# A change to a kernel

A Trainium2 kernel in Tile for eight cores. Each change is traced through the code before it is run; then its result is given, and at the end why.

## The inputs

From the reference program:

~~~python
kernel_name = 'mk_xattn_seq_d2_seqx_r4_04096b'
~~~

The reference program's inputs, by name, type and shape, before any split over the cores:

~~~text
x: bfloat16 [32, 112, 320]
ctx_2048: bfloat16 [32, 375, 512]
fside_S_0: bfloat16 [112]
L0_xattn_Wq: bfloat16 [320, 320]
L0_xattn_Wk: bfloat16 [320, 512]
L0_xattn_Wv: bfloat16 [320, 512]
L0_xattn_Wk_ip: bfloat16 [320, 512]
L0_xattn_Wv_ip: bfloat16 [320, 512]
L0_xattn_Wo: bfloat16 [320, 320]
L0_xattn_bo: bfloat16 [320]
L1_xattn_W_q: bfloat16 [320, 320]
L1_xattn_W_k: bfloat16 [512, 320]
L1_xattn_W_v: bfloat16 [512, 320]
L1_xattn_W_k_ip: bfloat16 [512, 320]
L1_xattn_W_v_ip: bfloat16 [512, 320]
L1_xattn_W_out: bfloat16 [320, 320]
L1_xattn_b_out: bfloat16 [320]
~~~

## The kernel

This version passes the check below. Parts that the changes do not touch are left out, as marked.

~~~python
import ml_dtypes
import numpy as np
from concourse import mybir
import concourse.bass as bass
F32 = mybir.dt.float32
BF = mybir.dt.bfloat16
AF = mybir.ActivationFunctionType
ALU = mybir.AluOpType
AX = mybir.AxisListType
I32 = mybir.dt.int32
SH = ("core_a", "core_b", "hbm")
NB, S, C, T, E, H = 4, 112, 320, 375, 512, 20
# ... lines 13 to 18 stand in the diff
LIM0 = (4.0 * 60.0) ** 2
LIM1 = (4.0 * 37.0) ** 2
RK0, RX, RV0, RWO, RL1 = 7500.0, 4900.0, 9500.0, 17500.0, 21000.0
# ... lines 22 to 27 stand in the diff
C1 = 8.0 * float(np.log(2.0))
Z1 = 256.0
def input_shard_spec():
    return {"x": (SH, None, None), "ctx_2048": (SH, None, None)}
def _tables():
    p = np.arange(128)
    k = p % 32
    ident = np.eye(128)
    bones = (p[:, None] // 16 == p[None, :] // 16)
    ipm = [((k >= 16 + 4 * b) & (k < 20 + 4 * b)) * 1.0 for b in range(NB)]
    def strip(cols):
        t = np.zeros((128, 72))
        for c, v in cols.items():
# ... lines 41 to 51 left out
    fx = np.zeros((2 + NB, 128, 32))
    fx[0, :, 8], fx[0, :, 9:] = mt, (1 - mt)[:, None]
    fx[1, :, 9:] = 1.0
    for b in range(NB):
        fx[2 + b, :, 4:] = ipm[b][:, None]
    tb = np.concatenate([ident, bones] + ss + [s0, s1, s4] + list(fx), 1).astype(np.float32).astype(ml_dtypes.bfloat16)
# ... lines 58 to 61 left out
def kernel(tc, ins, outs):
# ... lines 63 to 67 left out
    cx = ins["ctx_2048"][:, :, :].rearrange("b t c -> (b t) c")
    xf = ins["x"][:, :, :].rearrange("b t c -> (b t) c")
    pools = []
    def pool(name, bufs=1, psum=False):
        cm = tc.psum_pool(name=name, bufs=bufs) if psum else tc.sbuf_pool(name=name, bufs=bufs)
        pools.append(cm)
# ... lines 74 to 78 left out
    vp = pool("vp", 2)
    pp = pool("pp", 16)
    kp0 = pool("kp0", 2)
    prp = pool("prp", 6)
# ... lines 83 to 85 left out
    def ct(shape, dt, name):
        return cst.tile(shape, dt, name=name)
# ... lines 88 to 101 left out
    ctxT = ct([128, 4, 1536], BF, "ctxT")
    ctxE = ct([128, 4, 16], BF, "ctxE")
    nc.gpsimd.memset(ctxT[:, :, 1500:1536], 0.0)
# ... lines 105 to 107 left out
    e0, e1, e2, e3 = [pair_tile(f"e{i}") for i in range(4)]
    WkT, WkiT, WvT, WviT = e0[:, 0], e0[:, 1], e1[:, 1], e1[:, 0]
    sp, ac = nc.sync, nc.scalar
    xT = ct([128, 3, 448], BF, "xT")
    WqT = ct([128, 3, C], BF, "WqT")
    x_n = ct([S, NB, C], BF, "x_n")
# ... lines 114 to 116 left out
    def wT(t, src):
        sp.dma_start_transpose(t, src[:, :])
    def ctx_piece(a, b):
        sp.dma_start_transpose(ctxT[:, :, a:b], cx[a:b, :])
# ... lines 121 to 125 left out
    wT(WkT, ins["L0_xattn_Wk"])
    ctx_piece(0, 384)
    ac.dma_start(out=x_n[:], in_=ins["x"][:, :, :].rearrange("b s c -> s b c"))
    rows320(ac, wq_n, ins["L0_xattn_Wq"])
    ac.dma_start(out=tf[:], in_=tf_d[:, :])
    wT(WkiT, ins["L0_xattn_Wk_ip"])
    sp.dma_start(out=tb[:, 128:], in_=tb_d[:, 128:])
    wT(WvT, ins["L0_xattn_Wv"])
    wT(WviT, ins["L0_xattn_Wv_ip"])
# ... lines 135 to 137 left out
    sp.dma_start_transpose(ctxE[:], cx[1484:1500, :])
    nc.vector.tensor_copy(ctxT[:, :, 1488:1500], ctxE[:, :, 4:16])
    rows320(sp, wo_n, ins["L0_xattn_Wo"])
    for i in range(3):
        sp.dma_start(out=bo[:, i:i + 1], in_=ins["L0_xattn_bo"][OFF[i]:OFF[i] + 128].unsqueeze(1))
    Wki1 = wload(e2[:, 0], ins["L1_xattn_W_k_ip"])
# ... lines 144 to 152 stand in the diff
        sp.dma_start(
            out=Wout[32 * j:32 * j + 16, :, :],
            in_=ins["L1_xattn_W_out"][:, :].rearrange("(g j d) c -> j d g c", j=4, d=16)[j])
    bout = ct([128, C], BF, "bout")
    nc.gpsimd.memset(bout[:], 0.0)
    sp.dma_start(out=bout[0:1, :], in_=ins["L1_xattn_b_out"][:].unsqueeze(0))
    mbc = ct([128, S], BF, "mbc")
    sp.dma_start(out=mbc[:], in_=ins["fside_S_0"][:].unsqueeze(0).broadcast_to([128, S]))
    zeros = ct([128, 512], BF, "zeros")
# ... lines 162 to 167 stand in the diff
    nc.gpsimd.memset(U[:, :, :, TXT1:TXT1 + 1], Z1)
    Gip = ct([128, NB, 3, 4], BF, "Gip")
    xTb = ct([128, 3, 448], BF, "xTb")
    x1T = ct([128, 3, 448], BF, "x1T")
    WoT = ct([128, 5, C], BF, "WoT")
    q2 = [ct([128, 3, NB, 2, S], BF, f"q2_{l}") for l in range(2)]
    thr = [ct([128, NB, 3], F32, f"thr{l}") for l in range(2)]
    qmx = [ct([128, NB, 3], F32, f"qmx{l}") for l in range(2)]
    res = ct([S, NB, C], BF, "res")
    def gen():
        return pgen.tile([128, 512], F32, name="gen")
    cnt = [0]
    def evac(o, i, eng=None):
        if eng is None:
            cnt[0] += 1
            eng = "a" if cnt[0] % 2 else "v"
        if eng == "a":
# ... lines 185 to 197 stand in the diff
            for kc in range(4):
                nc.tensor.matmul(g[:, t0:t1], W[:, kc, OFF[mc]:OFF[mc] + 128], ctxT[:, kc, b * T + t0:b * T + t1],
                                 start=kc == 0, stop=kc == 3)
        nc.vector.tensor_copy(dst[:, mc, 0:T], g[:, 0:T])
    def vproj(W, b, tk):
        g = gen()
        for kc in range(4):
            a = b * T + tk * 128
            nc.tensor.matmul(g[:, 0:C], ctxT[:, kc, a:a + 128], W[:, kc, :], start=kc == 0, stop=kc == 3)
        return g[:, 0:C].rearrange("p (h d) -> p h d", h=H)
    def lim_a(l, b, K):
        m = wk.tile([128, 3], F32, name="mabs")
        nc.vector.tensor_reduce(m[:], K[:, :, 0:T + l], AX.X, ALU.max, apply_absolute_value=True)
        m2 = wk.tile([128, 4], BF, name="m2")
        nc.vector.tensor_tensor(m2[:, 0:3], m[:], m[:], ALU.mult)
        return m2
    def lim_b(l, b, m2):
        g = gen()
        nc.tensor.matmul(g[:, 0:3], bones, m2[:, 0:3], start=True, stop=True)
        r = thr[l][:, b, :]
        nc.vector.tensor_scalar(r, g[:, 0:3], (1.0 / LIM0, 1.0 / LIM1)[l], 1e-20, ALU.mult, ALU.add)
        nc.vector.reciprocal(r, r)
    def q_a(l, b, W, src):
        g = gen()
        for kcs in ((0, 1), (2,)):
# ... lines 223 to 229 stand in the diff
        nc.scalar.activation(sq[:], gq, AF.Square)
        qs = wk.tile([128, 3, 2, S], BF, name="qs")
        for e in range(2):
            nc.scalar.activation(qs[:, :, e, :], gq.rearrange("p (m s) -> p m s", m=3), AF.Copy, scale=tf[:, e:e + 1])
        return sq, qs
    def q_b(l, b, sq, qs):
        qn = gen()
        nc.tensor.matmul(qn[:, 0:3 * S], bones, sq[:], start=True, stop=True)
        qv = qn[:, 0:3 * S].rearrange("p (m s) -> p m s", m=3)
        gt = wk.tile([128, 3, S], BF, name="gt")
        nc.vector.tensor_tensor(gt[:], qv, thr[l][:, b, :].unsqueeze(2).broadcast_to([128, 3, S]), ALU.is_le)
# ... lines 241 to 247 stand in the diff
            self.l = l
        def pair(self, b, blks, K):
            ps = psc.tile([128, 2, 512], F32, name="ps")
# ... lines 251 to 257 stand in the diff
                                     K[lo:lo + 32, mc, tk * 128:(tk + 1) * 128],
                                     q2[self.l][lo:lo + 32, mc, b, :, :], start=True, stop=True)
            src = ps[:, :, 0:224 * n].rearrange("p r (s q) -> p s r q", s=n)
            if self.l:
                nc.scalar.activation(p[:, 0:n], src, AF.Exp, scale=0.25, bias=mC1[:])
            else:
                nc.scalar.activation(p[:, 0:n], src, AF.Exp, scale=0.25)
            return [(k, (p, s)) for s, k in enumerate(blks)]
    mC1 = ct([128, 1], F32, "mC1")
    nc.gpsimd.memset(mC1[:], -C1)
    def pv(acc, c0, blocks, rows, stat, first=None, **kw):
        for tk in range(3):
            p, s = blocks[tk]
            n = rows[tk]
            for j in range(4):
                st = tk == 0 if first is None else (first and tk == 0)
                nc.tensor.matmul(acc[32 * j:32 * j + 32, c0:c0 + S], stat(tk, j)[0:n],
                                 p[0:n, s, j // 2, (j % 2) * S:(j % 2 + 1) * S], start=st, stop=tk == 2,
                                 tile_position=(0, 32 * j), skip_group_check=first is not None)
# ... lines 277 to 280 left out
    def spread_mul(i, F, dst, other, g0, g1):
        n = (g1 - g0) * S
        gx = gen()
        for g in range(g0, g1):
            spread(i, F, g, gx[:, (g - g0) * S:(g - g0 + 1) * S])
        nc.vector.tensor_tensor(dst[:, g0:g1, :], gx[:, 0:n].rearrange("p (g s) -> p g s", s=S), other[:, g0:g1, :], ALU.mult)
    def rsqrt(x, out, name):
        shp = list(x.shape)
# ... lines 289 to 297 left out
    for cc in range(3):
        nc.gpsimd.tensor_copy(wo_e[:, cc], wo_n[:, cc].rearrange("p (h d) -> p h d", h=H).unsqueeze(2).broadcast_to([128, H, 2, 16]))
    A_, D_, P_ = "act", "dve", "pool"
    class Step:
        def __init__(self, f, pe, posts, deps, due, gen=0, ps=0, take=(), give=(), mode="m"):
            self.mode = mode
            self.f, self.pe, self.posts, self.deps, self.due = f, pe, posts, list(deps), due
            self.use = [("gen", gen), ("ps", ps)]
            self.take, self.give = take, give
            self.done = None
    steps = []
    def add(f, pe, posts=(), deps=(), due=0.0, **kw):
        st = Step(f, pe, list(posts), deps, due, **kw)
        steps.append(st)
        return st
    def at(t):
        st = Step(None, 0, [], [], 0)
        st.done = t
        return st
    SEQ = [(0, 0), (0, 1), (0, 2), (2, 0), (2, 1), (2, 2), (1, 0), (1, 1), (1, 2), (3, 0), (3, 1), (3, 2),
           (4, 0), (4, 1), (4, 2)]
    def score_of(i):
        return sorted({k // 2 for k in range(3 * i, 3 * i + 3)})
    RDY = {"k0": at(RK0), "x": at(RX), "v0": at(RV0), "wo": at(RWO), "l1": at(RL1), "ctx": [at(t) for t in RC]}
    def proj0(b, due, st):
        c = [RDY["ctx"][b]]
        def k(mc):
# ... lines 325 to 331 stand in the diff
                nc.gpsimd.memset(st["V"][:], 0.0)
                nc.scalar.activation(st["V"][:, 0, :, 0:16], vproj(WvT, b, 0), AF.Copy, scale=tf[:, 2:3])
            elif i == 1:
                nc.scalar.activation(st["V"][:, 0, :, 16:32], vproj(WviT, b, 0), AF.Copy, scale=tf[:, 3:4])
            else:
                nc.scalar.activation(st["V"][:, i - 1, :, 16:32], vproj(WviT, b, i - 1), AF.Copy)
# ... lines 338 to 344 stand in the diff
        st["q"] = add(lambda: q_b(0, b, st["sq"], st["qs"]), 180, [(D_, 440), (D_, 440), (D_, 420)], [lb, qa], due - 2000, gen=1, give=("sq",))
        st["k"] = ks
        st["v"] = []
        for i in range(4):
            st["v"].append(add(lambda i=i: v(i), 660, [(A_, 420)], c + [RDY["v0"]] + st["v"][:1], due - 1500 + 1000 * i, gen=1, take=("vp",) if i == 0 else ()))
    def att0(b, due, st, prev):
        d = {}
        q, V = st["q"], st["v"]
        def s(i):
            d.update(sc0.pair(b, SEQ[2 * i:2 * i + 2], st["K"]))
        def v(i):
            if i == 0:
                st["A"] = pacc.tile([128, 512], F32, name="accA")
                st["B"] = pacc.tile([128, 512], F32, name="accB")
                st["pvs"] = wk.tile([128, 5, S], BF, name="pvs")
            g = GO[i]
            blk = [d[g, tk] for tk in range(3)]
            pv(st["B"], S, blk, ROWS0, lambda tk, j: fixed(min(tk, 1)) if i == 4 else strip(min(tk, 1), 2 * i), first=i == 0)
            if i == 4:
                pv(st["B"], 0, blk, ROWS0, lambda tk, j: st["V"][:, tk, 4 * g + j, :], first=False)
            else:
                pv(st["A"], i * S, blk, ROWS0, lambda tk, j: st["V"][:, tk, 4 * g + j, :])
        def e1():
            st["F"] = wk.tile([128, S], BF, name="F")
            with nc.allow_low_precision(reason="matmul operand"):
                nc.vector.reciprocal(st["F"][:], st["B"][:, S:2 * S])
            st["o0"] = wk.tile([128, 5, S], BF, name="o0")
        def e1b():
            nc.scalar.activation(st["pvs"][:, 0:4, :], st["A"][:, 0:4 * S].rearrange("p (g s) -> p g s", s=S), AF.Copy)
            nc.scalar.activation(st["pvs"][:, 4, :], st["B"][:, 0:S], AF.Copy)
        def e3():
            gx = gen()
            for cc in range(3):
                for i in range(5):
                    nc.tensor.matmul(gx[:, cc * S:(cc + 1) * S], WoT[:, GO[i], OFF[cc]:OFF[cc] + 128], st["o0"][:, i, :],
                                     start=i == 0, stop=i == 4)
            nc.vector.tensor_tensor(x1T[:, :, b * S:(b + 1) * S], gx[:, 0:3 * S].rearrange("p (c s) -> p c s", c=3),
                                    xTb[:, :, b * S:(b + 1) * S], ALU.add)
        S_, V_ = [], []
        for i in range(8):
            S_.append(add(lambda i=i: s(i), 230, [(A_, 830 if i < 7 else 480)], [q], due + 1200 * i, ps=1, take=("pp",), mode="s",
                          give=("kp0",) if i == 7 else ()))
        for i in range(5):
            V_.append(add(lambda i=i: v(i), 350, [], [S_[k] for k in score_of(i)] + V + V_[-1:], due + 3600 * i * 0.667 + 3000,
                          mode="v", take=("acc",) if i == 0 else (), give=("vp",) + ("pp",) * 8 if i == 4 else ()))
        e = due + 14000
        f0 = add(e1, 0, [(D_, 850)], [V_[4]], e, take=("ep0",))
        f1 = add(e1b, 0, [(A_, 430), (A_, 170)], [V_[4]], e, give=("acc",))
        f2 = [add(lambda g0=g0, g1=g1: spread_mul(0, st["F"], st["o0"], st["pvs"], g0, g1), 58 * (g1 - g0), [(D_, 130 * (g1 - g0))], [f0, f1], e + 1500, gen=1, mode="t")
              for g0, g1 in ((0, 4), (4, 5))]
        st["x1"] = add(e3, 950, [(D_, 450)], f2 + [wo_step, xb_step], e + 2000, gen=1, give=("ep0",))
    def x_prep(h, c):
        t = pgen.tile([128, 1024], BF, name="gen")
        for b in range(2):
            nc.tensor.transpose(t[:, b * S:(b + 1) * S], x_n[:, 2 * h + b, OFF[c]:OFF[c] + 128], ident[0:S, 0:S])
        evac(xT[:, c, 2 * h * S:2 * (h + 1) * S], t[:, 0:2 * S])
    def wq_prep(c):
        t = pgen.tile([128, 1024], BF, name="gen")
        for r in range(3):
            nc.tensor.transpose(t[:, 128 * r:128 * r + 128], wq_n[:, r, OFF[c]:OFF[c] + 128], ident)
# ... lines 405 to 408 left out
    def wo_prep():
        for g in range(5):
            t = pgen.tile([128, 1024], BF, name="gen")
            for cc in range(3):
                nc.tensor.transpose(t[:, cc * 128:cc * 128 + 128], wo_e[:, cc, 4 * g:4 * g + 4].rearrange("p h u d -> p (h u d)"), ident)
            evac(WoT[:, g, :], t[:, 0:C])
    ctxS = ct([128, 4, 4, 32], BF, "ctxS")
    Vip = ct([128, C + 16], BF, "Vip")
    rn = ct([128, NB * 4], F32, "rn")
# ... lines 418 to 422 left out
    sc0, sc1 = Scores(0), Scores(1)
# ... lines 424 to 427 left out
    def rn_prep():
        sqS = wk.tile([128, 4, NB, 4], BF, name="sqS")
        ipc = ctxT[:, :, 0:1500].rearrange("p k (b t) -> p k b t", b=NB)[:, :, :, TXT1:T]
        nc.vector.tensor_tensor(sqS[:], ipc, ipc, ALU.mult)
        gn = gen()
        for kc in range(4):
            nc.tensor.matmul(gn[:, 0:16], ones128[:], sqS[:, kc].rearrange("p b t -> p (b t)"), start=kc == 0, stop=kc == 3)
# ... lines 435 to 439 left out
    def ctxS_prep():
        nc.gpsimd.memset(ctxS[:], 0.0)
        nc.gpsimd.memset(Vip[:, C:C + 16], 0.0)
        for kc in range(4):
            src = ctxT[:, kc, 0:1500].rearrange("p (b t) -> p b t", b=NB)[:, :, TXT1:T].unsqueeze(1).broadcast_to([128, 4, NB, 4])
            nc.gpsimd.tensor_copy(ctxS[:, kc, :, 16:32].rearrange("p j (b t) -> p j b t", b=NB), src)
    def vip_prep():
        g = gen()
        for kc in range(4):
            nc.tensor.matmul(g[:, 0:C], ctxS[:, kc].rearrange("p j c -> p (j c)"), Wvi1[:, kc, :], start=kc == 0, stop=kc == 3)
        nc.scalar.activation(Vip[:, 0:C], g[:, 0:C], AF.Copy)
# ... lines 451 to 461 stand in the diff
            g = gen()
            a = b * T + k * 128
            n = T - k * 128
            for kc in range(4):
                nc.tensor.matmul(g[:, 0:n], ctxT[:, kc, a:a + 128], ctxT[:, kc, a:a + n], start=kc == 0, stop=kc == 3)
            m = ROWS1[k]
            nc.vector.tensor_copy(U[:, b, k, k * 128:k * 128 + m], g[:, 0:m])
            nc.vector.tensor_copy(Gip[:, b, k, :], g[:, n - 4:n])
            if k < 2:
# ... lines 471 to 477 stand in the diff
        st["q"] = add(lambda: q_b(1, b, st["sq"], st["qs"]), 180, [(D_, 440), (D_, 440), (D_, 420)], [lb, qa], due - 2500, gen=1, give=("sq",))
        st["v"] = [add(lambda i=i: nc.scalar.activation(V1[:, b, i, :, 0:16], vproj(Wv1, b, i), AF.Copy), 660, [(A_, 420)], c, due - 4000 + 300 * i, gen=1)
                   for i in range(3)]
        st["u"] = [add(lambda k=k: gram(k), 2.05 * (T - 128 * k), [(D_, 200), (D_, 330 - 130 * k), (P_, 400)], c + [rn_step], due - 3500 + 300 * k, gen=1)
                   for k in range(3)]
    def att1(b, due, st, last):
        d = {}
        pr = {}
        def s(i):
            d.update(sc1.pair(b, SEQ[2 * i:2 * i + 2], KT1[:, :, b]))
        def v(i):
            if i == 0:
                st["A"] = pacc.tile([128, 512], F32, name="accA")
                st["B"] = pacc.tile([128, 512], F32, name="accB")
                st["pvs"] = wk.tile([128, 5, S], BF, name="pvs")
            g = GO[i]
            blk = [d[g, tk] for tk in range(3)]
            if i == 4:
                pv(st["B"], 0, blk, ROWS1, lambda tk, j: V1[:, b, tk, 4 * g + j, :], first=False)
            else:
                pv(st["A"], i * S, blk, ROWS1, lambda tk, j: V1[:, b, tk, 4 * g + j, :])
        def u(i, m):
            g = GO[i]
            n = ROWSU[m]
            up = gen()
            for k in range(m + 1):
                p, sl = d[g, k]
                kn = ROWS1[k]
                nc.tensor.matmul(up[0:n, 0:448], U[0:kn, b, k, m * 128:m * 128 + n],
                                 p[0:kn, sl].rearrange("p r q -> p (r q)"), start=k == 0, stop=k == m)
            p, sl = d[g, m]
            t = prp.tile([128, 1, 2, 224], BF, name="pr")
            nc.vector.tensor_tensor(t[0:n, 0], up[0:n, 0:448].rearrange("p (r q) -> p r q", r=2), p[0:n, sl], ALU.mult)
            pr[i, m] = (t, 0)
        def n(i):
            pv(st["B"], 2 * S, [pr[i, m] for m in range(3)], ROWSU, lambda tk, j: strip(8 if tk == 2 else 3, 8 + i), first=i == 0)
            t = pr[i, 2][0]
            for j in range(4):
                nc.tensor.matmul(st["B"][32 * j:32 * j + 32, S:2 * S], strip(2, i)[0:ROWSU[2]], t[0:ROWSU[2], 0, j // 2, (j % 2) * S:(j % 2 + 1) * S],
                                 start=False, stop=True, tile_position=(0, 32 * j), skip_group_check=True)
        def e1():
# ... lines 519 to 522 left out
            rsqrt(zz[:], st["F"][:], "zr")
            for nm in ("ob", "fu", "pe", "pm", "nu", "o1"):
                st[nm] = wk.tile([128, 5, S], BF, name=nm)
        def e1b():
            nc.scalar.activation(st["pvs"][:, 0:4, :], st["A"][:, 0:4 * S].rearrange("p (g s) -> p g s", s=S), AF.Copy)
            nc.scalar.activation(st["pvs"][:, 4, :], st["B"][:, 0:S], AF.Copy)
# ... lines 529 to 535 stand in the diff
                                     q2[1][lo:lo + 32, mc, b, j % 2, :], start=True, stop=True, tile_position=(lo, 32 * j))
            w = (i1 - i0) * S
            nc.vector.scalar_tensor_tensor(st["fu"][:, i0:i1, :].rearrange("p g s -> p (g s)"), gx[:, 0:w], tf[:, 5 + b:6 + b],
                                           st["ob"][:, i0:i1, :].rearrange("p g s -> p (g s)"), ALU.mult, ALU.add)
            nc.scalar.activation(st["pe"][:, i0:i1, :], st["fu"][:, i0:i1, :], AF.Exp, scale=tf[:, 9 + b:10 + b])
            nc.vector.scalar_tensor_tensor(st["pm"][:, i0:i1, :], st["pe"][:, i0:i1, :], tf[:, 9 + b:10 + b],
# ... lines 542 to 547 left out
                    nc.tensor.matmul(z4[32 * j:32 * j + 32, 0:S], w[32 * j:32 * j + 32], st["pe"][32 * j:32 * j + 32, g, :],
                                     start=g == 0, stop=g == 4, tile_position=(32 * j, 32 * j))
            st["F4"] = wk.tile([128, S], BF, name="F4")
            with nc.allow_low_precision(reason="matmul operand"):
                nc.vector.reciprocal(st["F4"][:], z4[:, 0:S])
        def e5(g0, g1):
            gi = gen()
            for g in range(g0, g1):
                for j in range(4):
                    h = 4 * GO[g] + j
                    nc.tensor.matmul(gi[32 * j:32 * j + 32, (g - g0) * S:(g - g0 + 1) * S], Vip[32 * j:32 * j + 32, 16 * h:16 * h + 32],
                                     st["pm"][32 * j:32 * j + 32, g, :], start=True, stop=True, tile_position=(32 * j, 32 * j))
            w = (g1 - g0) * S
            nc.scalar.activation(st["nu"][:, g0:g1, :], gi[:, 0:w].rearrange("p (g s) -> p g s", s=S), AF.Copy)
        def e5b(g0, g1):
            spread_mul(2, st["F4"], st["o1"], st["nu"], g0, g1)
            if not last:
                nc.vector.tensor_tensor(st["o1"][:, g0:g1, :], st["o1"][:, g0:g1, :], st["ob"][:, g0:g1, :], ALU.add)
        def e6a():
            st["go"] = gen()
            for kc in range(3):
                w = 64 if kc == 2 else 128
                nc.tensor.matmul(st["go"][0:S, kc * 128:kc * 128 + w], x1T[:, kc, b * S:(b + 1) * S], ident[:, 128 - w:128],
                                 start=kc == 0, stop=False, skip_group_check=True)
            nc.tensor.matmul(st["go"][0:S, 0:C], one_row[:], bout[:], start=False, stop=False, skip_group_check=True)
            for g in range(5 if last else 0):
                nc.tensor.matmul(st["go"][0:S, 0:C], st["ob"][:, g, :], Wout[:, GO[g], :], start=False, stop=False, skip_group_check=True)
        def e6b():
            ov = st["go"][0:S, 0:C]
            for g in range(5):
                nc.tensor.matmul(ov, st["o1"][:, g, :], Wout[:, GO[g], :], start=False, stop=g == 4, skip_group_check=True)
            nc.scalar.activation(res[:, b, :], ov, AF.Copy)
        S_, V_, N_ = [], [], []
        for i in range(8):
            S_.append(add(lambda i=i: s(i), 230, [(A_, 830 if i < 7 else 480)], [st["q"]], due + 1900 * i, ps=1, take=("pp",), mode="s"))
        for i in range(5):
            sc = [S_[k] for k in score_of(i)]
# ... lines 585 to 591 stand in the diff
        f2 = [add(lambda g0=g0, g1=g1: spread_mul(1, st["F"], st["ob"], st["pvs"], g0, g1), 58 * (g1 - g0), [(D_, 130 * (g1 - g0))], [f0, f1], e + 1000, gen=1, mode="t")
              for g0, g1 in G2]
        f3 = [add(lambda i0=i0, i1=i1: e3(i0, i1), 60 * (i1 - i0), [(D_, 70 + 117 * (i1 - i0)), (A_, 190 + 95 * (i1 - i0)), (D_, 70 + 117 * (i1 - i0))], f2, e + 2000, gen=1, mode="t")
              for i0, i1 in ((0, 2), (2, 5))]
        f4 = add(e4, 290, [(D_, 850)], f3, e + 3000, gen=1, mode="t")
        f5 = [add(lambda g0=g0, g1=g1: e5(g0, g1), 58 * (g1 - g0), [(A_, 100 + 95 * (g1 - g0))], f3 + [vip_step], e + 3100, gen=1, mode="t") for g0, g1 in G2]
        f6 = [add(lambda g0=g0, g1=g1: e5b(g0, g1), 58 * (g1 - g0), [(D_, (130 if last else 200) * (g1 - g0) + (0 if last else 60))], f5 + [f4], e + 4000, gen=1, mode="t")
              for g0, g1 in G2]
        f7 = add(e6a, 1350 if last else 520, [], f2, e + 3200 if last else e + 5500, take=("go",))
        st["out"] = add(e6b, 830, [(A_, 330)], f6 + [f7], e + 6000, give=("ep1", "go"))
# ... lines 602 to 604 left out
    def flags():
        fl = wk.tile([128, 2, NB, 3], F32, name="fl")
# ... lines 607 to 616 left out
    def flags_send():
        with tc.collective(replica_groups=[list(range(8))], shared_outs=[allf[:]], sems=1) as cc:
            (recv,) = cc.sems
            cc.remote_dma_broadcast_einops(allf[:], myf[:], remote_sem=recv, repeat="R p f -> S p R f")
            cc.wait_inc(recv, 16, acquire=[allf[:]])
        fr = wk.tile([1, 1], F32, name="fs")
        nc.vector.tensor_reduce(fr[:], allf[:].rearrange("p r f -> p (r f)"), AX.X, ALU.max)
        nc.vector.tensor_copy(flag_i[:], fr[:])
    wo_step = add(wo_prep, 1100, [(A_, 400), (D_, 400)], [RDY["wo"]], DUE0[0] + 9000, gen=2)
# ... lines 626 to 631 stand in the diff
    xb_step = add(xb_prep, 0, [(P_, 4200)], x_steps[0] + x_steps[1] + [RDY["wo"]], DUE0[0] + 6500)
    vip_step = add(vip_prep, 660, [(A_, 420)], [cs_step, RDY["l1"]], DUE1[0] + 8000, gen=1)
    s0 = [{} for _ in range(NB)]
    s1 = [{} for _ in range(NB)]
    for b in range(NB):
        proj0(b, DUE0[b], s0[b])
        att0(b, DUE0[b], s0[b], None)
    for b in range(NB):
        proj1(b, DUE1[b], s1[b], s0[b])
        att1(b, DUE1[b], s1[b], b == NB - 1)
    add(flags, 60, [(D_, 700)], [s0[b]["q"] for b in range(NB)] + [s1[b]["q"] for b in range(NB)], DUE1[3] + 9000, gen=1)
# ... lines 643 to 661 stand in the diff
                key = (max(r, clk["pe"] + SLACK), st.due - (STICK if st.mode == mode else LEAVE if mode != "m" and st.mode != "m" else 0) * (st.pe > 0))
                if best is None or key < best[0]:
# ... lines 664 to 670 stand in the diff
                t += 109 if st.mode != mode else 0
                mode = st.mode
            if st.pe:
                clk["pe"] = t
            for t_ in st.take:
                tok[t_].remove(min(tok[t_]))
            for e, c in st.posts:
                t = max(t + 110, clk[e]) + c
                clk[e] = t
            st.done = t
            for k, n in st.use:
                for _ in range(n):
                    bank[k].remove(min(bank[k]))
# ... lines 684 to 689 stand in the diff
        for st in plan(steps):
            st.f()
    every = [shr.tile([S, 8, C], BF, name=f"every{b}", tag=f"e{b}") for b in range(NB)]
    def send(src, b):
        with tc.collective(replica_groups=[list(range(8))], shared_outs=[every[b][:]], sems=1) as cc:
            (recv,) = cc.sems
            cc.remote_dma_broadcast_einops(every[b][:], src[:, b, :], remote_sem=recv, repeat="R p f -> S p R f")
            cc.wait_inc(recv, 16, acquire=[every[b][:]])
        nc.sync.dma_start(out=out[:, :, :].rearrange("(r b) s c -> b s r c", b=NB)[b], in_=every[b][:])
    flags_send()
    for b in range(NB):
# ... lines 701 to 704 left out
    with tc.If(flag > 0):
        exact_path(tc, ins, send, tb_d, tf_d)
    for cm in reversed(pools[:2]):
        cm.__exit__(None, None, None)
def exact_path(tc, ins, send, tb_d, tf_d):
    nc = tc.nc
    pools = []
    def pool(name, bufs=1, psum=False):
        cm = tc.psum_pool(name=name, bufs=bufs) if psum else tc.sbuf_pool(name=name, bufs=bufs)
        pools.append(cm)
# ... lines 715 to 718 left out
    def ct(shape, name, dt=BF):
        return cst.tile(shape, dt, name="x_" + name)
    def wt(shape, name, dt=BF):
        return wk.tile(shape, dt, name="x_" + name)
    def bank(name="x_g", dt=F32):
# ... lines 724 to 729 left out
    nc.sync.dma_start(out=mask[:], in_=ins["fside_S_0"][:].unsqueeze(1))
# ... lines 731 to 738 left out
    def transposed(dst, src, r, c):
        for kr, m in chunks(r):
            for kc, n in chunks(c):
                t = bank("x_t", BF)
                nc.tensor.transpose(t[0:n, 0:m], src[0:m, kr, kc * 128:kc * 128 + n], ident[0:m, 0:m])
                nc.vector.tensor_copy(dst[0:n, kc, kr * 128:kr * 128 + m], t[0:n, 0:m])
        return dst
    def w_t(name):
        r, c = ins[name].shape
        nat = wk.tile([128, 3, E], BF, name="x_nat")
        load(nat[:, :, 0:c], ins[name], r)
        return transposed(ct([128, (c + 127) // 128, r], name), nat, r, c)
    def w_n(name):
        r, c = ins[name].shape
        return load(ct([128, (r + 127) // 128, c], name), ins[name], r)
    def row(name):
        t = ct([1, C], name)
        nc.sync.dma_start(out=t[:], in_=ins[name][:].unsqueeze(0))
# ... lines 757 to 761 left out
    res = ct([S, NB, C], "res")
# ... lines 763 to 766 left out
    def head(W, act, h, n, t0, t1, name):
        g = bank()
        mm(g[0:16, 0:t1 - t0], lambda k, m: W[0:m, k, 16 * h:16 * h + 16], lambda k, m: act[0:m, k, t0:t1], n)
        o = wt([16, T], name)
        nc.vector.tensor_copy(o[:, 0:t1 - t0], g[0:16, 0:t1 - t0])
        return o[:, 0:t1 - t0]
    def natural(W, actT, t0, t1, name):
        o = wt([128, 3, C], name)
        for k, m in chunks(t1 - t0):
            g = bank()
            mm(g[0:m, 0:C], lambda kc, mc: actT[0:mc, kc, t0 + 128 * k:t0 + 128 * k + m], lambda kc, mc: W[0:mc, kc, :], E)
            nc.vector.tensor_copy(o[0:m, k, :], g[0:m, 0:C])
        return o
    def softmax(s, n, scale):
# ... lines 781 to 783 left out
        e = wt([S, T], "e", F32)
# ... lines 785 to 790 left out
    def finish_layer(o, W, bias, resid, dst):
        ob = wt([128, 1, C], "ob")
        nc.vector.tensor_copy(ob[0:S, 0], o)
        oT = transposed(wt([128, 3, S], "oT"), ob, S, C)
        g = bank()
        for k, m in chunks(C):
            nc.tensor.matmul(g[0:S, 0:C], oT[0:m, k, :], W[0:m, k, :], start=k == 0, stop=False)
        nc.tensor.matmul(g[0:S, 0:C], ones[:], bias[:], start=False, stop=True)
        nc.vector.tensor_tensor(dst, g[0:S, 0:C], resid, ALU.add)
    for b in range(NB):
        xn = wt([128, 1, C], "xn")
        nc.sync.dma_start(out=xn[0:S, 0, :], in_=ins["x"][b, :, :])
        cn = wt([128, 3, E], "cn")
        load(cn, ins["ctx_2048"][b, :, :], T)
        cT = transposed(wt([128, 4, T], "cT"), cn, T, E)
        xT = transposed(wt([128, 3, S], "xT"), xn, S, C)
        sets = ((0, TXT0, "k", natural(W0["v"], cT, 0, TXT0, "va")), (TXT0, T, "k_ip", natural(W0["v_ip"], cT, TXT0, T, "vb")))
        o = bank("x_o")
        for h in range(H):
            q = head(W0["q"], xT, h, C, 0, S, "q")
            pts = []
            for t0, t1, kn, V in sets:
                k = head(W0[kn], cT, h, E, t0, t1, "k")
                g = bank()
                nc.tensor.matmul(g[0:S, 0:t1 - t0], q, k, start=True, stop=True)
                _, pT = softmax(g[0:S, 0:t1 - t0], t1 - t0, 0.25)
                pts += [(pT[0:m, c, :], V[0:m, c, 16 * h:16 * h + 16]) for c, m in chunks(t1 - t0)]
            for i, (p, V) in enumerate(pts):
# ... lines 819 to 822 left out
        V = natural(W1["v"], cT, 0, TXT1, "va")
        Vi = natural(W1["v_ip"], cT, TXT1, T, "vb")
        ipn = wt([128, 1, E], "ipn")
        nc.sync.dma_start(out=ipn[0:4, 0, :], in_=ins["ctx_2048"][b, TXT1:T, :])
        sq = wt([S, E], "sq", F32)
        n2 = wt([S, 1], "n2", F32)
        nc.scalar.activation(sq[0:4], ipn[0:4, 0], AF.Square, accum_out=n2[0:4])
# ... lines 830 to 835 left out
        for c, m in chunks(TXT1):
            g = bank()
            mm(g[0:m, 0:4], lambda kc, mc: cT[0:mc, kc, 128 * c:128 * c + m], lambda kc, mc: ipT[0:mc, kc, :], E)
            nc.vector.tensor_copy(G[0:m, c, :], g[0:m, 0:4])
        o = bank("x_o")
        for h in range(H):
            q = head(W1["q"], xT, h, C, 0, S, "q")
            k = head(W1["k"], cT, h, E, 0, TXT1, "k")
            ki = head(W1["k_ip"], cT, h, E, TXT1, T, "ki")
            g = bank()
            nc.tensor.matmul(g[0:S, 0:TXT1], q, k, start=True, stop=True)
            _, pT = softmax(g[0:S, 0:TXT1], TXT1, 0.25)
            qs = bank()
            mm(qs[0:S, 0:E], lambda c, m: pT[0:m, c, :], lambda c, m: cn[0:m, c, :], TXT1)
            sq = wt([S, E], "sq", F32)
            n2 = wt([S, 1], "n2", F32)
            nc.scalar.activation(sq[:], qs[0:S, 0:E], AF.Square, accum_out=n2[:])
# ... lines 853 to 857 left out
            mm(g[0:S, 0:4], lambda c, m: pT[0:m, c, :], lambda c, m: G[0:m, c, :], TXT1)
# ... lines 859 to 866 left out
            pts = [(pT[0:m, c, :], V[0:m, c, 16 * h:16 * h + 16]) for c, m in chunks(TXT1)] + [(piT[0:4, 0, :], Vi[0:4, 0, 16 * h:16 * h + 16])]
            for i, (p, v) in enumerate(pts):
                nc.tensor.matmul(o[0:S, 16 * h:16 * h + 16], p, v, start=i == 0, stop=i == len(pts) - 1)
        finish_layer(o[0:S, 0:C], W1["out"], bias[1], x1[0:S, 0, :], res[:, b, :])
    for b in range(NB):
# ... lines 872 to 874 left out
~~~

## The check

Each version is built for the chip and then run in the instruction-level simulator with its race detector on. The run must end, and the outputs must be finite and agree with the reference within bounds. A version can fail by a data race, a semaphore race, a deadlock, NaN or inf, wrong values, a read of memory that it has not written, or a refusal by the build. The simulator fills memory that was never written with NaN and refuses most reads of bytes that still belong to an earlier tile. Tile gives a tile its slot at its first write; tiles of one tag take their slots in the order in which the code first writes them, while other ready work may be reordered; a deadlock over slots is found when the kernel is built. The race detector takes semaphore waits and drains, with what follows from them, as order. Queue order serves between TensorE's matmuls and transposes, except in the row-tile case below; on another engine it does not order a compute instruction's write after an earlier compute instruction's read, whatever the distance. It also counts as data races, when nothing orders them, two engines on one PSUM bank and 32-partition quadrant, reads included; two matmuls from different row tiles of one tiling mode into one bank and quadrant; and two Pool instructions in which different Q7 cores both read or both write the same 16 partitions, the cores being counted from each operand's start partition. A wait on an engine's compute instruction covers its earlier compute instructions. Most reads of SBUF or PSUM bytes last written under another tensor's name are refused, padding included.

## Change 1, to the kernel above

~~~diff
--- before.py
+++ after.py
@@ -13,6 +13,7 @@
 TXT0, TXT1 = 77, 371
 KP = 400
 OFF = (0, 128, 192)
+OFFQ = (OFF, (0, 128, 256))
 ROWS0 = (128, 128, 119)
 ROWS1 = (128, 128, 115)
 ROWSU = (128, 128, 116)
@@ -22,6 +23,7 @@
 RC = (5800.0, 12800.0, 14300.0, 16500.0)
 DUE0 = (19300.0, 28600.0, 69600.0, 99700.0)
 DUE1 = (53500.0, 74900.0, 111000.0, 125600.0)
+EOFF = (20000.0, 20000.0, 20000.0, 20000.0)
 SLACK = 65.0
 STICK = 1350.0
 LEAVE = 920.0
@@ -144,9 +146,10 @@
     Wk1 = wload(e2[:, 1], ins["L1_xattn_W_k"])
     Wv1 = wload(e3[:, 0], ins["L1_xattn_W_v"])
     Wvi1 = wload(e3[:, 1], ins["L1_xattn_W_v_ip"])
-    Wq1 = ct([128, 3, C], BF, "Wq1")
-    sp.dma_start(out=Wq1[:, 0:2, :], in_=ins["L1_xattn_W_q"][0:256, :].rearrange("(k p) c -> p k c", p=128))
-    sp.dma_start(out=Wq1[:, 2, :], in_=ins["L1_xattn_W_q"][192:320, :])
+    Wq1 = ct([128, 3, C + 64], BF, "Wq1")
+    nc.gpsimd.memset(Wq1[:, :, C:C + 64], 0.0)
+    sp.dma_start(out=Wq1[:, 0:2, 0:C], in_=ins["L1_xattn_W_q"][0:256, :].rearrange("(k p) c -> p k c", p=128))
+    sp.dma_start(out=Wq1[:, 2, 0:C], in_=ins["L1_xattn_W_q"][192:320, :])
     Wout = ct([128, 5, C], BF, "Wout")
     nc.gpsimd.memset(Wout[:], 0.0)
     for j in range(4):
@@ -162,6 +165,8 @@
     nc.vector.memset(zeros[:], 0.0)
     KT1 = ct([128, 3, NB, KP], BF, "KT1")
     nc.gpsimd.memset(KT1[:, :, :, TXT1:KP], 0.0)
+    nc.gpsimd.memset(KT1[64:128, 2], 0.0)
+    Wk01 = ct([128, 2, 4, 128], BF, "Wk01")
     V1 = ct([128, NB, 3, H, 32], BF, "V1")
     nc.gpsimd.memset(V1[:, :, :, :, 16:32], 0.0)
     U = ct([128, NB, 3, TXT1 + 1], BF, "U")
@@ -185,13 +190,20 @@
             nc.scalar.activation(o, i, AF.Copy)
         else:
             nc.vector.tensor_copy(o, i)
-    def kproj(dst, W, b, t0, t1, mc):
+    def kproj1(b, mc):
         g = gen()
-        n = t1 - t0
+        m = 64 if mc == 2 else 128
         for kc in range(4):
-            nc.tensor.matmul(g[:, 0:n], W[:, kc, OFF[mc]:OFF[mc] + 128], ctxT[:, kc, b * T + t0:b * T + t1],
+            nc.tensor.matmul(g[0:m, 0:TXT1], Wk1[:, kc, 128 * mc:128 * mc + m], ctxT[:, kc, b * T:b * T + TXT1],
                              start=kc == 0, stop=kc == 3)
-        nc.vector.tensor_copy(dst[:, mc, t0:t1], g[:, 0:n])
+        nc.vector.tensor_copy(KT1[0:m, mc, b, 0:TXT1], g[0:m, 0:TXT1])
+    def kproj01(dst, b):
+        g = gen()
+        for t0, t1, i in ((0, TXT0, 0), (TXT0, T, 1)):
+            for kc in range(4):
+                nc.tensor.matmul(g[:, t0:t1], Wk01[:, i, kc, :], ctxT[:, kc, b * T + t0:b * T + t1], start=kc == 0, stop=kc == 3)
+        nc.vector.tensor_copy(dst[64:128, 2, 0:T], g[64:128, 0:T])
+        nc.vector.tensor_copy(KT1[0:64, 2, b, 0:TXT1], g[0:64, 0:TXT1])
     def kproj0(dst, b, mc):
         g = gen()
         for t0, t1, W in ((0, TXT0, WkT), (TXT0, T, WkiT)):
@@ -223,7 +235,7 @@
             for mc in range(3):
                 for kc in kcs:
                     lo = 64 if kc == 2 else 0
-                    nc.tensor.matmul(g[:, mc * S:(mc + 1) * S], W[lo:128, kc, OFF[mc]:OFF[mc] + 128],
+                    nc.tensor.matmul(g[:, mc * S:(mc + 1) * S], W[lo:128, kc, OFFQ[l][mc]:OFFQ[l][mc] + 128],
                                      src[lo:128, kc, b * S:(b + 1) * S], start=mc == 0 and kc == 0, stop=kc == 2, skip_group_check=True)
         gq = g[:, 0:3 * S]
         sq = wk.tile([128, 3 * S], BF, name="sq")
@@ -241,7 +253,7 @@
         nc.vector.tensor_tensor(q2[l][:, :, b], qs[:], gt[:].unsqueeze(2).broadcast_to([128, 3, 2, S]), ALU.mult)
         nc.vector.tensor_reduce(qmx[l][:, b, :], qv, AX.X, ALU.max)
     G_MC = (0, 0, 1, 1, 2)
-    G_R = (0, 2, 0, 2, 2)
+    G_R = ((0, 2, 0, 2, 2), (0, 2, 0, 2, 0))
     GO = (0, 2, 1, 3, 4)
     class Scores:
         def __init__(self, l):
@@ -251,7 +263,7 @@
             p = pp.tile([128, 2, 2, 224], BF, name="p")
             n = len(blks)
             for s, (g, tk) in enumerate(blks):
-                mc, r0 = G_MC[g], G_R[g]
+                mc, r0 = G_MC[g], G_R[self.l][g]
                 for r in range(2):
                     lo = 32 * (r0 + r)
                     nc.tensor.matmul(ps[:, r, s * 224:(s + 1) * 224],
@@ -325,7 +337,12 @@
             if mc == 0:
                 st["K"] = kp0.tile([128, 3, KP], BF, name="KT0")
                 nc.gpsimd.memset(st["K"][:, :, T:KP], 0.0)
-            kproj0(st["K"], b, mc)
+                if b:
+                    nc.gpsimd.memset(st["K"][0:64, 2, 0:T], 0.0)
+            if b and mc == 2:
+                kproj01(st["K"], b)
+            else:
+                kproj0(st["K"], b, mc)
         def v(i):
             if i == 0:
                 st["V"] = vp.tile([128, 3, H, 32], BF, name="V0")
@@ -338,7 +355,8 @@
         prev = []
         ks = []
         for mc in range(3):
-            ks.append(add(lambda mc=mc: k(mc), 780, [(D_, 480)], c + [RDY["k0"]] + ks[:1], due - 6000 + 100 * mc, gen=1, take=("kp0",) if mc == 0 else ()))
+            both = b > 0 and mc == 2
+            ks.append(add(lambda mc=mc: k(mc), 780, [(D_, 480)] * (1 + both), c + [RDY["k0"]] + ks[:1] + [k01_step] * both, due - 6000 + 100 * mc, gen=1, take=("kp0",) if mc == 0 else ()))
         la = add(lambda: st.update(m2=lim_a(0, b, st["K"])), 0, [(D_, 1300), (D_, 150)], ks, due - 4500, take=("m2",))
         lb = add(lambda: lim_b(0, b, st["m2"]), 60, [(D_, 130), (D_, 150)], [la], due - 2500, gen=1, give=("m2",))
         qa = add(lambda: st.update(zip(("sq", "qs"), q_a(0, b, WqT, xT))), 550, [(A_, 340), (A_, 430), (A_, 430)], x_steps[b // 2] + wq_steps, due - 4600, gen=1, take=("sq",))
@@ -451,11 +469,15 @@
     def kip_proj():
         g = gen()
         for mc in range(3):
+            m = 64 if mc == 2 else 128
             for kc in range(4):
-                nc.tensor.matmul(g[:, 16 * mc:16 * mc + 16], Wki1[:, kc, OFF[mc]:OFF[mc] + 128],
+                nc.tensor.matmul(g[0:m, 16 * mc:16 * mc + 16], Wki1[:, kc, 128 * mc:128 * mc + m],
                                  ctxT[:, kc, 0:1500].rearrange("p (b t) -> p b t", b=NB)[:, :, TXT1:T], start=kc == 0, stop=kc == 3)
-        for mc in range(3):
-            nc.vector.tensor_copy(KT1[:, mc, :, TXT1 + 1:T + 1], g[:, 16 * mc:16 * mc + 16].rearrange("p (b t) -> p b t", b=NB))
+            nc.vector.tensor_copy(KT1[0:m, mc, :, TXT1 + 1:T + 1], g[0:m, 16 * mc:16 * mc + 16].rearrange("p (b t) -> p b t", b=NB))
+    def k01_prep():
+        for i, W in enumerate((WkT, WkiT)):
+            nc.gpsimd.tensor_copy(Wk01[:, i, :, 0:64], Wk1[:, :, 256:320])
+            nc.gpsimd.tensor_copy(Wk01[:, i, :, 64:128], W[:, :, 256:320])
     def proj1(b, due, st, st0):
         c = [RDY["ctx"][b], RDY["l1"]]
         def gram(k):
@@ -471,7 +493,8 @@
                 nc.vector.tensor_scalar(U[:, b, k, (k + 1) * 128:TXT1], g[:, 128:n - 4], 2.0, None, ALU.mult)
             nc.gpsimd.tensor_tensor(V1[:, b, k, :, 16 + 4 * b:20 + 4 * b], Gip[:, b, k, :].unsqueeze(1).broadcast_to([128, H, 4]),
                                     rn[:, 4 * b:4 * b + 4].unsqueeze(1).broadcast_to([128, H, 4]), ALU.mult)
-        ks = [add(lambda mc=mc: kproj(KT1[:, :, b], Wk1, b, 0, TXT1, mc), 770, [(D_, 480)], c, due - 9000 + 100 * mc, gen=1) for mc in range(3)]
+        ks = [add(lambda mc=mc: kproj1(b, mc), 770, [(D_, 480)], c, due - 9000 + 100 * mc, gen=1) for mc in range(2 if b else 3)]
+        ks += [st0["k"][2]] if b else []
         la = add(lambda: st.update(m2=lim_a(1, b, KT1[:, :, b])), 0, [(D_, 1300), (D_, 150)], ks + [kip_step], due - 5500, take=("m2",))
         lb = add(lambda: lim_b(1, b, st["m2"]), 60, [(D_, 130), (D_, 150)], [la], due - 4000, gen=1, give=("m2",))
         qa = add(lambda: st.update(zip(("sq", "qs"), q_a(1, b, Wq1, x1T))), 550, [(A_, 340), (A_, 430), (A_, 430)], [st0["x1"], RDY["l1"]], due - 4600, gen=1, take=("sq",))
@@ -529,7 +552,7 @@
         def e3(i0, i1):
             gx = gen()
             for i in range(i0, i1):
-                mc, r0 = G_MC[GO[i]], G_R[GO[i]]
+                mc, r0 = G_MC[GO[i]], G_R[1][GO[i]]
                 for j in range(4):
                     lo = 32 * (r0 + j // 2)
                     nc.tensor.matmul(gx[32 * j:32 * j + 32, (i - i0) * S:(i - i0 + 1) * S], KT1[lo:lo + 32, mc, b, TXT1 - 15 - 4 * b:TXT1 + 17 - 4 * b],
@@ -585,7 +608,7 @@
             V_.append(add(lambda i=i: v(i), 175, [], sc + st["v"] + st["u"] + V_[-1:] + (N_[:1] if i == 4 else []), due + 3000 + 3200 * i, mode="v", take=("acc",) if i == 0 else ()))
             U_ = [add(lambda i=i, m=m: u(i, m), 235 * (m + 1), [(D_, 560)], sc + st["u"], due + 3300 + 3200 * i + 500 * m, gen=1, take=("prp",)) for m in range(3)]
             N_.append(add(lambda i=i: n(i), 230, [], U_ + N_[-1:] + V_[:1], due + 6500 + 3200 * i, mode="v", give=("prp",) * 3 + (("pp",) * 8 if i == 4 else ())))
-        e = due + 20000
+        e = due + EOFF[b]
         f0 = add(e1, 0, [(A_, 200), (D_, 300), (D_, 250)] + [(D_, 300)] * 6, [N_[4], V_[4]], e, take=("ep1",))
         f1 = add(e1b, 0, [(A_, 430), (A_, 170)], [N_[4], V_[4]], e, give=("acc",))
         G2 = ((0, 4), (4, 5))
@@ -626,6 +649,7 @@
     rn_step = add(rn_prep, 60, [(D_, 2500)], [RDY["ctx"][3]], DUE1[0] - 9000, gen=1)
     kip_step = add(kip_proj, 400, [(D_, 300)], [RDY["ctx"][3], RDY["l1"]], DUE1[0] - 9000, gen=1)
     cs_step = add(ctxS_prep, 0, [(P_, 3000)], [RDY["ctx"][3]], DUE1[0] - 5000)
+    k01_step = add(k01_prep, 0, [(P_, 1500)], [RDY["l1"]], DUE0[1] - 9000)
     x_steps = [[add(lambda h=h, c=c: x_prep(h, c), 150, [((A_, 350), (D_, 300))[c % 2]], [RDY["x"]], (-6000.0, 6000.0)[h] + DUE0[0], gen=1) for c in range(3)]
                for h in range(2)]
     wq_steps = [add(lambda c=c: wq_prep(c), 270, [((D_, 400), (A_, 450))[c % 2]], [RDY["x"]], DUE0[0] - 5500, gen=1) for c in range(3)]
@@ -643,19 +667,30 @@
     def plan(steps):
         clk = {"pe": 0.0, A_: 0.0, D_: 0.0, P_: 0.0}
         bank = {"gen": [0.0] * 4, "ps": [0.0]}
-        tok = {"acc": [0.0], "kp0": [0.0] * 2, "vp": [0.0] * 2, "prp": [0.0] * 6, "pp": [0.0] * 16, "sq": [0.0] * 2, "m2": [0.0] * 2, "ep0": [0.0], "ep1": [0.0], "go": [0.0]}
-        todo, order, mode = list(steps), [], ""
-        while todo:
+        tok = {"acc": [0.0], "kp0": [0.0] * 2, "vp": [0.0] * 2, "prp": [0.0] * 6, "pp": [0.0] * 16, "sq": [0.0] * 2, "m2": [0.0] * 2, "ep0": [0.0], "ep1": [0.0] * 2, "go": [0.0]}
+        order, mode = [], ""
+        users = {}
+        left = {}
+        ready = []
+        for st in steps:
+            open_ = {id(x): x for x in st.deps if x.done is None}
+            left[id(st)] = len(open_)
+            for x in open_:
+                users.setdefault(x, []).append(st)
+            if not open_:
+                ready.append(st)
+        while ready:
             best = None
-            for st in todo:
-                if any(x.done is None for x in st.deps):
+            for st in ready:
+                r = max([clk["pe"] if st.pe else 0.0] + [x.done + 110 for x in st.deps])
+                ok = True
+                for t in set(st.take):
+                    k = st.take.count(t)
+                    ok = ok and len(tok[t]) >= k
+                    if ok:
+                        r = max(r, sorted(tok[t])[k - 1])
+                if not ok:
                     continue
-                need = {}
-                for t in st.take:
-                    need[t] = need.get(t, 0) + 1
-                if any(len(tok[t]) < k for t, k in need.items()):
-                    continue
-                r = max([clk["pe"] if st.pe else 0.0] + [x.done + 110 for x in st.deps] + [sorted(tok[t])[k - 1] for t, k in need.items()])
                 for k, n in st.use:
                     if n:
                         r = max(r, sorted(bank[k])[n - 1])
@@ -664,7 +699,7 @@
                     best = (key, r, st)
             assert best, "no step can run"
             _, r, st = best
-            todo.remove(st)
+            ready.remove(st)
             order.append(st)
             t = r + st.pe
             if st.pe:
@@ -684,6 +719,11 @@
                     bank[k].append(t + 110)
             for t_ in st.give:
                 tok[t_].append(t)
+            for u in users.get(id(st), []):
+                left[id(u)] -= 1
+                if not left[id(u)]:
+                    ready.append(u)
+        assert len(order) == len(steps)
         return order
     with tc.manual_schedule(engines={mybir.EngineType.PE}):
         warm(11)
~~~

### Trace

1. The hunks, in order:
- `OFFQ`: new channel offsets, (0,128,256) for layer 1.
- `EOFF`: 20000 four times, a planner constant.
- `Wq1`: widened to 384 columns; Pool zeroes 320:384, DMAs fill 0:320.
- `KT1`: extra Pool memset of `KT1[64:128, 2]`; new tile `Wk01`.
- `kproj` becomes `kproj1` and `kproj01`; each uses one `gen` bank and copies to KT1 (and to the layer-0 K).
- `q_a`: columns from `OFFQ[l]`.
- `G_R`: per layer; group 4 of layer 1 goes from 2 to 0. `Scores.pair` uses it.
- `proj0`: a memset of `K[0:64,2,0:T]`, and `kproj01` for b>0.
- `kip_proj`, `k01_prep`, and the `ks` list of `proj1`.
- `e3` of att1: `G_R[1]`.
- `e = due + EOFF[b]`; `k01_step`; planner with a ready list, and `ep1` tokens 1 to 2.

2. Layer 1 layout. Chunk mc=2 formerly held channels 192..319, so heads 16..19 (channels 256..319) sat on partitions 64..127. Now it holds 256..319 on partitions 0..63. Is Q moved the same way? `W[lo:128, kc, OFFQ[l][mc]:OFFQ[l][mc] + 128]` with mc=2 reads columns 256:384 of `Wq1`; 320:384 are the zeros. All 384 columns have a writer. WqT has 320 columns and keeps `OFF`, 192:320. Consistent.

3. Who writes `KT1[:, 2]`? For b=0, `kproj1(0, 2)` with m=64 writes `KT1[0:64,2,0,0:371]`. For b=1..3, `range(2)` gives mc 0 and 1, and `kproj01` writes `KT1[0:64, 2, b, 0:TXT1]`. Partitions 64..127 come from the memset. `kip_proj` writes columns 372..375, and column 371 is the earlier zero. `lim_a` for l=1 reads 0:376 on all partitions, all written.

4. `kproj01` by hand: token range 0:77 uses `Wk01[:,0]` (Wk1 columns 256..319, then WkT's), and 77:375 uses `Wk01[:,1]` with WkiT. Rows 0..63 of g are therefore the layer-1 key for every token that is copied to KT1 (0:371), and rows 64..127 the layer-0 key. The second group's start clears bits, not data, and the first group is complete by then. 375 fp32 fit one bank. `Wk01[:, i, :, 0:64]` and `64:128` are both written for i=0 and 1, and `k01_step` precedes by dependency. Values agree.

5. Zero key rows: could the limit become inf? m=0 gives 0·(1/LIM)+1e-20, whose reciprocal is 1e20, finite in fp32. `qv <= 1e20` holds. For layer 0 with b>0, `K[0:64,2]` is zero while Q there is not, but group 4 of layer 0 reads only rows 64..127. The flag lines are left out; nothing printed makes inf.

6. The two Pool memsets of KT1: the first starts at partition 0 over columns 371:400, the second at partition 64 over all of mc=2. They overlap on partitions 64..127, columns 371:400. Counted from each start, cores 4..7 write those partitions in the first and cores 0..3 in the second. The check counts that as a race if no wait stands between; the printed lines put none there, and whether Tile emits one for this pair cannot be read off. A possible fault, left open.

7. Row tiles in `Scores.pair`. A bank `ps[:, r]` receives two blocks, from rows 32·(r0+r). Do pairs mix r0 in layer 1? SEQ runs group 0, 2, 1, 3, 4, three blocks each. Pair 1 is g0,g2 (r0 0,0); pair 4 is g1,g3 (2,2); pair 5 is g3; pair 6 is g4,g4 (0,0); pair 7 is g4. No pair mixes. The next tile in the slot waits for the Exp that read the earlier one. Closed.

8. Row tiles in `e3`. The call is `for i0, i1 in ((0, 2), (2, 5))`, unchanged, and each call takes one bank, `gx = gen()`. The output is `gx[32 * j:32 * j + 32, (i - i0) * S:(i - i0 + 1) * S]` with `tile_position=(lo, 32 * j)`, `lo = 32 * (r0 + j // 2)`. Does one quadrant receive different row tiles?
- Call (0,2): i=0,1 gives GO 0,2, r0 0,0. For j=0 lo is 0 and 0. One row tile per quadrant.
- Call (2,5), formerly: i=2,3,4 gives GO 1,3,4, r0 2,2,2. For j=0 lo=64 in all three.
- Call (2,5), now: r0 is 2,2,0. For j=0, i=2 and i=3 have lo=64, and i=4 has lo=0; for j=3, lo is 96, 96, then 32.
So in quadrant 0 of the one bank, row tile 64 writes columns 0:112 and 112:224, and row tile 0 writes 224:336. All are 32×32 tiles of one mode.

9. Is anything ordering them? The matmuls of i=3 and i=4 follow each other on TensorE; the reader of `gx` (`scalar_tensor_tensor`) comes only after the loop, so no other engine is waited for between them. The Trainium skill's PSUM page says different row tiles may not access one bank at the same time, that software must synchronise them, and that such a pair raises the collision error. Tile leaves these same-engine TensorE writes to queue order, which does not serve across row tiles of one tiling mode in one bank and quadrant. Disjoint columns do not help, since the unit is bank and quadrant.

10. Remaining places. `e5` and `e4` use row tile 32j into quadrant j, consistent. With `ep1` at two tokens, att1's tiles can be live for two batches; the pool depth of `wk` is left out. The ready list runs the same dependency test as before, and `assert len(order) == len(steps)` guards it.

11. Weighing: step 8 occurs in every att1 call, on four batches, on any schedule that keeps the written TensorE order. Step 6 is only possible and is of the same class. Arithmetic otherwise agrees. The forecast is a race between row tiles in the `gx` bank of `e3`.

Verdict before the run: it fails with a data race (chance of passing: 5 in 100).

### Result

The version failed with a data race.

~~~text
concourse.bass_interp.WorkerRaceCondition: Worker process crashed during simulation: 1 (exit code 1), 2 (exit code 1), 3 (exit code 1), 4 (exit code 1), 5 (exit code 1), 6 (exit code 1), 7 (exit code 1), 8 (exit code 1)
Worker 1 raised bass_rust.PsumBankConflict: PSUM bank conflict (core 0): PE WRITE(gen_1779) and the earlier PE WRITE(gen_1779) both use PSUM bank 5, partitions 0-31, and nothing orders them: the earlier instruction is PE instruction #2126 and engine PE is only synchronized with PE instructions through #2034. PSUM collision: two Tensor Engine matmuls from different row tiles (stationary operands at SBUF partitions 64 and 0, tiling mode 32x32) write the same PSUM bank quadrant (partitions 0-31 and 0-31) without ordering. The PE array runs different row tiles of one tiling mode concurrently; on t [cut]
Prior Instruction I-1784 :  PE Matmult out=[dt.float32@gen_1779_set+112:[[512, 32], [1, 112]]] in=[dt.bfloat16@q2_1_200_set+172928:[[2688, 32], [1, 112]], dt.bfloat16@KT1_187_set+309156:[[4800, 32], [1, 32]]] start_tensor_calc=True stop_tensor_calc=True tile_size=(32, 32) tile_position=(64, 0) ldweights=False  layer=timed_kernel
Current Instruction I-1788 :  PE Matmult out=[dt.float32@gen_1779_set+224:[[512, 32], [1, 112]]] in=[dt.bfloat16@q2_1_200_set+1792:[[2688, 32], [1, 112]], dt.bfloat16@KT1_187_set+3556:[[4800, 32], [1, 32]]] start_tensor_calc=True stop_tensor_calc=True tile_size=(32, 32) tile_position=(0, 0) ldweights=False  layer=timed_kernel
Prior Instruction Traceback:
File "kernel.py", line 731, in kernel
st.f()
File "kernel.py", line 617, in <lambda>
f3 = [add(lambda i0=i0, i1=i1: e3(i0, i1), 60 * (i1 - i0), [(D_, 70 + 117 * (i1 - i0)), (A_, 190 + 95 * (i1 - i0)), (D_, 70 + 117 * (i1 - i0))], f2, e + 2000, gen=1, mode="t")
File "kernel.py", line 558,
~~~

## Trying a fix

Steps 8 and 9 found this: the message's stationary operands at partitions 64 and 0 are `i=3` and `i=4` of `e3(2, 5)`, at +112 and +224 of gen_1779, partitions 0-31. The earlier write is PE #2126, and PE is synchronized only through #2034. Group 4 needs its own bank.

~~~diff
--- before.py
+++ after.py
@@ -616,5 +616,5 @@
               for g0, g1 in G2]
         f3 = [add(lambda i0=i0, i1=i1: e3(i0, i1), 60 * (i1 - i0), [(D_, 70 + 117 * (i1 - i0)), (A_, 190 + 95 * (i1 - i0)), (D_, 70 + 117 * (i1 - i0))], f2, e + 2000, gen=1, mode="t")
-              for i0, i1 in ((0, 2), (2, 5))]
+              for i0, i1 in ((0, 2), (2, 4), (4, 5))]
         f4 = add(e4, 290, [(D_, 850)], f3, e + 3000, gen=1, mode="t")
         f5 = [add(lambda g0=g0, g1=g1: e5(g0, g1), 58 * (g1 - g0), [(A_, 100 + 95 * (g1 - g0))], f3 + [vip_step], e + 3100, gen=1, mode="t") for g0, g1 in G2]
~~~

The calls now hold r0 0,0, then 2,2, then 0, each in its own `gen` tile, so no quadrant of a bank sees two row tiles before its readers release it. `f4` and `f5` still depend on all of `f3`. The extra step per batch shifts the planned TensorE order and takes one more short-lived `gen` bank, so a slot deadlock or a later hidden fault is possible. Step 6's memsets precede the reported KT1 read, and were not what stopped the run. Chance of passing: 85 in 100.

The patched version passed the check.

The pass confirms that giving group 4 its own `gen` bank removes the conflict in `e3`, and that no slot deadlock or further fault hid behind it; the patched version was not run on a chip. In the message #2126 is the earlier write, and what PE is synchronized with ends at #2034, so it does not reach #2126. The patch cures the fault and keeps the whole change. It gives up the shared bank and joint evacuation of groups 1, 3 and 4, adding one vector, Exp and vector round per batch.

## Why change 1 failed

The deciding rule, which the PSUM page and the message both give, is that matmuls from different row tiles of one tiling mode must not write one bank and quadrant unordered, and queue order does not serve. Before the change groups 1, 3 and 4 all had r0 = 2, so each quadrant saw one row tile. The chip has this hazard too: that page measured error 1004 at four or more fp32 columns, and here there are 112.

The trace in hindsight. Steps 8 and 9 decided it. Recounted, the pairs of step 7 mix no r0, j=3 in step 8 gives 96, 96, 32, and the 372..375 and 0:376 of step 3 hold.

Step 6 left open the two Pool memsets of `KT1`, which overlap on partitions 64..127 from different start partitions. The patched version keeps both and passed, so the check found them ordered; that Tile's tracking of one tile's writes supplies the wait is likely, not shown.

Step 5 rested on left-out flag lines, and step 10 on the unseen depth of `wk`; the patched version's pass brought no fault from either.

To carry over. When a change moves a group of operands to other SBUF partitions, recompute the row tile of every small matmul that reads them, and check wherever several groups share one PSUM bank for two row tiles of one tiling mode writing one quadrant with nothing but queue order between them.
